# A change to a kernel

A Trainium2 kernel in raw Bass. Each change is traced through the code before it is run; then its result is given, and at the end why.

## The inputs

From the reference program:

~~~python
kernel_name = 'mk_flamingo_gated_d1_seqx_r2_c4f081'
~~~

The reference program's inputs, by name, type and shape:

~~~text
x: float32 [8, 100, 1024]
ctx_512: float32 [8, 722, 256]
g_xattn: float32 [1]
g_ffn: float32 [1]
L0_xattn_Wq: float32 [1024, 1024]
L0_xattn_Wkv_expand: float32 [2048, 256]
L0_xattn_Wout: float32 [1024, 1024]
L0_ffn_w1: float32 [4096, 1024]
L0_ffn_w2: float32 [1024, 4096]
~~~

## The kernel

This version passes the check below. Parts that the changes do not touch are left out, as marked.

~~~python
from contextlib import ExitStack
import concourse.bass as bass
from concourse import mybir
F32 = mybir.dt.float32
BF16 = mybir.dt.bfloat16
F8 = mybir.dt.float8e4
F16 = mybir.dt.float16
I16 = mybir.dt.int16
I32 = mybir.dt.int32
ALU = mybir.AluOpType
ACT = mybir.ActivationFunctionType
AX = mybir.AxisListType
P = 128
B, S, H = 8, 100, 1024
L = 256
HD = 64
F = 4096
N = B * S
HALF = N // 2
HB = B // 2
KC = H // P
LC = L // P
FC = F // P
LN_EPS = 1e-5
Q_EPS = 1e-5
Q_MAX = 127.0
NEG = -3.0e38
TINY = 1e-30
EXPONENT = 0x7F800000
TOP = 2.0 ** 14
XN_SCALE = 2.0 ** 10
NSTAGE = 4
NTILE = FC
NWI = 4
NJOB = 2 * KC
HG = 4
HSLOTS = FC + HG
LAG = 7
NGROUP = 4 * KC
def flamingo_layer(nc, x_tok, x_t, ctx_t, wq, wkv, wv, wout, w1, w2, g_attn, g_ffn, out_t):
    with ExitStack() as ctx:
        def sb(name, shape, dt):
            return ctx.enter_context(nc.sbuf_tensor(name, shape, dt))
        def sem(name):
            return ctx.enter_context(nc.semaphore(name))
        def sems(names):
            return [sem(name) for name in names.split()]
        region_x = sb("region_x", [P, KC * N], F32)
# ... lines 49 to 53 left out
        wv_all = region_aw[:, 0:LC * H]
# ... lines 55 to 74 left out
        NSM = 4
# ... lines 76 to 86 left out
        e_bc = stage[:, 0, 0:2 * HALF].rearrange("p (r t) -> p r t", r=2)
        region_i = sb("region_i", [P, NWI * H], I16)
        wint = region_i[:].rearrange("p (r m) -> p r m", r=NWI)
        hint = region_i[:, 0:2 * HALF].rearrange("p (r t) -> p r t", r=2)
        y_sb = region_i[:, 2 * HALF:6 * HALF].bitcast(F32).rearrange("p (r t) -> p r t", r=2)
        run4 = sb("run4", [P, HALF], F32)
        diag = sb("diag", [S, 2, HALF], F32)
        ident = sb("ident", [P, P], F32)
        ident_b = sb("ident_b", [P, P], BF16)
        ones = sb("ones", [P, P], F32)
        mask = sb("mask", [S, S], BF16)
        bn = sb("bn", [S, B, 2, 6], F32)
        mv = sb("mv", [S, B, 2], F32)
# ... lines 100 to 110 left out
        wm = sb("wm", [P, NJOB + 2], F32)
        wg = sb("wg", [P, NJOB + 2], F32)
        ws = sb("ws", [P, NJOB + 1], F32)
        wi = sb("wi", [P, NJOB + 1], F32)
        bank = [ctx.enter_context(nc.psum_tensor(f"bank{i}", [P, 512], F32)) for i in range(8)]
# ... lines 116 to 120 left out
        wkv_in = [sem(f"wkv_in{r}") for r in range(2)]
        wout_in = [sem(f"wout_in{r}") for r in range(3)]
        stage_in = [sem(f"stage_in{r}") for r in range(NSTAGE)]
        consts_made, dve_own, pool_own, act_own, gate_done = sems("consts_made dve_own pool_own act_own gate_done")
        ln1_act, ln1_var, ln1_sd, ln1_ready, x_normed = sems("ln1_act ln1_var ln1_sd ln1_ready x_normed")
        x_normed_pool, tr1_done, xn_hi, xn_lo = sems("x_normed_pool tr1_done xn_hi xn_lo")
        wv_in, v_wm, v_wg, v_ws, wm_done, wg_done, ws_done = sems("wv_in v_wm v_wg v_ws wm_done wg_done ws_done")
        w_hi, w_lo = sems("w_hi w_lo")
        proj_done, qk_out, v_out, scores_done, max_done = sems("proj_done qk_out v_out scores_done max_done")
        exp_done, rcp_done, normed, p_turned, pT_out, pv_done = sems("exp_done rcp_done normed p_turned pT_out pv_done")
        attn_out, attn_lo = sems("attn_out attn_lo")
        abs_done, sums_done, tot_done, scale_done, w_int = sems("abs_done sums_done tot_done scale_done w_int")
        w_quant, w_sign = sems("w_quant w_sign")
        o_done, x2_out, x2_turned, mean_done, xc_done = sems("o_done x2_out x2_turned mean_done xc_done")
        ln2_var, ln2_root, k_done, xi_done, xb_done = sems("ln2_var ln2_root k_done xi_done xb_done")
        xq_turned, xq_out, d_diag, d_done, d_out = sems("xq_turned xq_out d_diag d_done d_out")
        f1_done, f1_scaled, h_done, run_done, run_turned = sems("f1_done f1_scaled h_done run_done run_turned")
        se_diag, se_done, s_out, h_mul, h_int, hq_done = sems("se_diag se_done s_out h_mul h_int hq_done")
        f2_done, y_scaled, y_added = sems("f2_done y_scaled y_added")
        MEAN_SLOT = 14
        SUM_W1 = (0, "S", 0)
        slot_units = {-2: [(0, "K", 0), (0, "K", 1), (0, "V", 0), (0, "V", 1)], -1: [(0, "Q", 0), (0, "Q", 1)]}
        for c in range(1, KC):
            s = 4 * (c - 1)
            slot_units[s] = [(c, "K", 0), (c, "K", 1)]
            slot_units[s + 1] = [(c, "Q", 0)]
            slot_units[s + 2] = [(c, "Q", 1)]
            slot_units[s + 3] = [(c, "V", 0), (c, "V", 1)]
        slot_units[MEAN_SLOT].append(SUM_W1)
        slot_units[4 * (KC - 1)] = slot_units.pop(4 * (KC - 1) - 2)
        slot_units[4 * (KC - 1) - 2] = slot_units.pop(4 * (KC - 1) - 3)
        part_of_q = {}
        for c in range(1, KC):
            s = 4 * (c - 1)
            part_of_q[s, (c, "Q", 0)] = range(2)
            if c < KC - 1:
                part_of_q[s + 1, (c, "Q", 0)] = range(2, KC)
                part_of_q[s + 1, (c, "Q", 1)] = range(1)
                part_of_q[s + 2, (c, "Q", 1)] = range(1, KC)
            else:
                part_of_q[s + 1, (c, "Q", 0)] = range(2, 5)
                part_of_q[s + 2, (c, "Q", 0)] = range(5, KC)
        unit_order = [u for s in sorted(slot_units) for u in slot_units[s]]
        NUMBER = {u: n for n, u in enumerate(unit_order)}
        reader = {"K": qk_out, "Q": qk_out, "V": v_out, "S": scale_done}
        COPIED = {u: sum(reader[v[1]] is reader[u[1]] for v in unit_order[:n + 1]) for n, u in enumerate(unit_order)}
        HEAD_START = {29: 0, 30: 1, 31: 2}
        def unit_copied(e, unit):
            e.wait_ge(reader[unit[1]], COPIED[unit])
        def projected(e, unit):
            e.wait_ge(proj_done, NUMBER[unit] + 1)
        job_slot = {4 * (c - 2): c for c in range(2, KC)} | {9 + 2 * o: KC + o for o in range(KC)}
        ORDER = [0, 1] + [job_slot[t] for t in sorted(job_slot)]
        AT = {job: n for n, job in enumerate(ORDER)}
        def job_data(job):
            if job < KC:
                return wq_raw[:, job % 2], wq_p[:, job % 2], wq_in[job % 2], 16 * (job // 2 + 1)
            o = job - KC
            return wout_raw[:, o % 3], wout_p[:, :, o], wout_in[o % 3], 16 * (o // 3 + 1)
        NT = 4 * NTILE
        FIRST_ROUND = MEAN_SLOT + 1
        FFN_SLOT = 47
        def slot_of(n):
            p, k = divmod(n, NTILE)
            if p == 2:
                return 28 + k // 2 if k < 4 else 26 + k if k < 8 else 34 + (k - 8) * 10 // 24
            if p == 3:
                return FFN_SLOT - 2 + k // 2 if k < NSTAGE else FFN_SLOT + k - NSTAGE
            return (2 * k // 5, FIRST_ROUND + 2 * k // 5)[p]
        LOADS = (0, NTILE, 2 * NTILE - NSTAGE, 3 * NTILE - NSTAGE)
        def load_of(n):
            p, k = divmod(n, NTILE)
            return LOADS[p] + k - (NSTAGE if p % 2 else 0)
        def tile_of(k):
            return (k - NSTAGE) % NTILE
# ... lines 196 to 198 left out
        LAST_SLOT = slot_of(NT - 1)
        def tiles_rounded(s):
            return [n // (2 * NTILE) * NTILE + n % NTILE for n in tiles_of.get(s, []) if n // NTILE % 2]
        def stage_tile(n):
            return stage[:, load_of(n) % NSTAGE, :]
        def stage_wait(e, n):
            e.wait_ge(stage_in[load_of(n) % NSTAGE], 16 * (load_of(n) // NSTAGE + 1))
        def stage_free(e, n):
            load = load_of(n) - NSTAGE
            if load < 0:
                return
            w, i = divmod(load, 2 * NTILE - NSTAGE)
            if i < NTILE - NSTAGE:
                e.wait_ge(abs_done, w * NTILE + i + 1)
            else:
                e.wait_ge(w_int, w * NTILE + i - (NTILE - NSTAGE) + 1)
        def by_dve(t):
            return t % 2 == 0 and not NTILE + NSTAGE <= t < NTILE + 24
        def quantised(e, t):
            e.wait_ge(w_quant if by_dve(t) else w_sign, sum(by_dve(v) == by_dve(t) for v in range(t + 1)))
        def all_quantised(e, w):
            last = NTILE * (w + 1) - 1
            quantised(e, last)
            quantised(e, max(t for t in range(last) if by_dve(t) != by_dve(last)))
        def quantised_tile(t):
            w, k = divmod(t, NTILE)
            i = tile_of(k)
            return w1_q[:, i] if w == 0 else w2_q[:, i // 4, i % 4 * KC:(i % 4 + 1) * KC]
        AT_OUTPUT_DVE = {8: [("stats", 0)], 9: [("stats", 1), ("absmax", 0)], 10: [("stats", 2), ("absmax", 1)],
                         11: [("stats", 3), ("var", 0), ("absmax", 2)], 12: [("absmax", 3), ("scales", 0)],
                         13: [("sum", 1)]}
        AT_BLOCK_PE = {1: [("x2", 4)], 5: [("x2", 5)], 9: [("x2", 6)], 14: [("x2", 7)],
                       23: [("xq", 4)], 25: [("xq", 5)], 27: [("xq", 6)], 29: [("xq", 7)], 31: [("d", 1)]}
        AT_BLOCK_DVE = {2: [("stats", 4)], 5: [("absmax", 4)], 6: [("stats", 5)], 9: [("absmax", 5)],
# ... lines 233 to 235 left out
        AT_BLOCK_ACT = {3: [("centre", 4)], 7: [("centre", 5)], 11: [("centre", 6)], 15: [("centre", 7)],
                        18: [("round", 4)], 20: [("round", 5)], 22: [("round", 6)], 23: [("xq", 4)],
                        24: [("round", 7)], 25: [("xq", 5)], 27: [("xq", 6)], 29: [("xq", 7)], 31: [("d", 1)]}
        def h_slots(q, count=1):
            r = q % (HSLOTS + HG)
            return h_ring[:, r:r + count, :] if r < HSLOTS else h_more[:, r - HSLOTS:r - HSLOTS + count, :]
        block = ctx.enter_context(nc.Block())
        @block.sync
        def _(sp):
            def load_wq(c):
                if c >= 2:
                    sp.wait_ge(w_lo, AT[c - 2] + 1)
                sp.dma_start(wq_raw[:, c % 2], wq[c]).then_inc(wq_in[c % 2], 16)
            def load_wkv(c):
                if c >= 2:
                    projected(sp, (c - 2, "V", 1))
                sp.dma_start(wkv_sb[:, c % 2], wkv[c]).then_inc(wkv_in[c % 2], 16)
            def load_wout(o):
                if o >= 3:
                    sp.wait_ge(w_lo, AT[KC + o - 3] + 1)
                sp.dma_start(wout_raw[:, o % 3], wout[o]).then_inc(wout_in[o % 3], 16)
            def load_tile(n):
                p, k = divmod(n, NTILE)
                if p % 2 and k < NSTAGE:
                    return
                stage_free(sp, n)
                sp.dma_start(stage_tile(n), (w1, w2)[p // 2][tile_of(k) if p % 2 else k])\
                    .then_inc(stage_in[load_of(n) % NSTAGE], 16)
# ... lines 264 to 271 left out
            load_wkv(1)
            sp.dma_start(wv_all, wv).then_inc(wv_in, 16)
            sp.dma_start(gates[:, 0:1], g_attn).then_inc(g_in, 16)
            sp.dma_start(gates[:, 1:2], g_ffn).then_inc(g_in, 16)
# ... lines 276 to 303 left out
        def _(pool):
            pool.memset(ident[:], 0.0).then_inc(pool_own, 1)
            pool.memset(ident_b[:], 0.0).then_inc(pool_own, 1)
            pool.memset(mask[:], 0.0).then_inc(pool_own, 1)
            pool.memset(minus_half[:], -0.5).then_inc(pool_own, 1)
            pool.memset(ones[:], 1.0).then_inc(consts_made, 1)
            pool.wait_ge(pool_own, 4)
            for m in (ident, ident_b):
                pool.affine_select(out=m[:], in_=m[:], compare_op=ALU.not_equal, fill=1.0, base=0,
                                   pattern=[[-1, P]], channel_multiplier=1).then_inc(consts_made, 1)
            pool.affine_select(out=mask[:], in_=mask[:], compare_op=ALU.is_ge, fill=NEG, base=0,
                               pattern=[[-1, S]], channel_multiplier=1).then_inc(consts_made, 1)
            def round_tile(n):
                p, i = divmod(n, NTILE)
                t = p // 2 * NTILE + i
                stage_wait(pool, n)
                if i == 0:
                    pool.wait_ge(scale_done, p // 2 + 1)
                if t >= NWI:
                    quantised(pool, t - NWI)
                nc.gpsimd.tensor_scalar(wint[:, t % NWI, :], stage_tile(n), wtot[:, p // 2, 2:3], 0.0,
                                        ALU.mult, ALU.add).then_inc(w_int, 1)
            def spread_max(job):
                n = AT[job]
                pool.wait_ge(wm_done, n + 1)
                nc.gpsimd.partition_all_reduce(wg[:, job:job + 1], wm[:, job:job + 1], P,
                                               bass.bass_isa.ReduceOp.max).then_inc(wg_done, 1)
            def inverse_root(half, var, done):
                hs = slice(half * HB, (half + 1) * HB)
                pool.wait_ge(var, half + 1)
                nc.gpsimd.tensor_tensor(tiny[:, 2, hs], tiny[:, 0, hs], minus_half[:], ALU.pow).then_inc(done, 1)
            def ln1_norm(half):
                pool.wait_ge(ln1_ready, half + 1)
                for b in range(half * HB + 1, (half + 1) * HB, 2):
                    nc.gpsimd.tensor_scalar(x_rows[:, b, :], x_rows[:, b, :], tiny[:, 2, b:b + 1], tiny[:, 6, b:b + 1],
                                            ALU.mult, ALU.add).then_inc(x_normed_pool, 1)
            ln1_norm(0)
            spread_max(0)
            ln1_norm(1)
            spread_max(1)
            for s in range(LAST_SLOT + 1):
                if 1 <= s <= NGROUP:
                    g = s - 1
                    pool.wait_ge(rcp_done, g + 1)
                    nc.gpsimd.tensor_tensor(sm[:, g % NSM], sm[:, g % NSM],
                                            srcp[:, g % 2, :].to_broadcast([S, HB, S]), ALU.mult).then_inc(normed, 1)
                if s == 1:
                    pool.wait_ge(v_wm, 1)
                    nc.gpsimd.partition_all_reduce(wg[:, NJOB:NJOB + 2], wm[:, NJOB:NJOB + 2], P,
                                                   bass.bass_isa.ReduceOp.max).then_inc(v_wg, 1)
                if s in job_slot:
                    spread_max(job_slot[s])
                if s in (FFN_SLOT - 4, FFN_SLOT + 17):
                    inverse_root(s // FFN_SLOT, ln2_var, ln2_root)
                for n in tiles_of.get(s, []):
                    if n // NTILE % 2 == 1:
                        round_tile(n)
            for half in range(2):
                pool.wait_ge(s_out, half + 1)
                for j in range(FC):
                    q = half * FC + j
                    pool.wait_ge(h_done, q + 1)
                    h = h_slots(q)[:, 0]
                    nc.gpsimd.tensor_tensor(h, h, s_bc, ALU.mult).then_inc(h_mul, 1)
        @block.scalar
        def _(act):
            def root(dst, src):
                return nc.scalar.activation(dst, src, ACT.Sqrt)
            def ln1_sums(b):
                act.wait_ge(x_in[b], 16)
                if b > 1:
                    act.wait_ge(ln1_act, b // 2)
                nc.scalar.activation(scratch, x_rows[:, b, :], ACT.Copy, accum_out=sums[:, 0, b:b + 1])\
                    .then_inc(act_own, 1)
                act.wait_ge(act_own, b // 2 * 2 + 1)
                nc.scalar.mul(tiny[:, 7, b:b + 1], sums[:, 0, b:b + 1], -1.0 / H).then_inc(act_own, 1)
                act.wait_ge(act_own, b // 2 * 2 + 2)
                nc.scalar.activation(scratch, x_rows[:, b, :], ACT.Square, bias=tiny[:, 7, b:b + 1],
                                     accum_out=sums[:, 1, b:b + 1]).then_inc(ln1_act, 1)
            def ln1_root(half):
                act.wait_ge(ln1_var, half + 1)
                root(tiny[:, 1, half * HB:(half + 1) * HB], tiny[:, 0, half * HB:(half + 1) * HB]).then_inc(ln1_sd, 1)
            def copy_xn(m):
                half, c = divmod(m, KC)
                act.wait_ge(tr1_done, m + 1)
                nc.scalar.copy(xn_T[:, 0, c, half * HALF:(half + 1) * HALF], bank[3 + m % 5][:, 0:HALF])\
                    .then_inc(xn_hi, 1)
            def split_hi(job):
                raw, pair, _, _ = job_data(job)
                act.wait_ge(ws_done, AT[job] + 1)
                if 2 <= job < KC:
                    projected(act, (job - 2, "Q", 1))
                nc.scalar.activation(pair[:, 0], raw, ACT.Copy, scale=ws[:, job:job + 1]).then_inc(w_hi, 1)
            def copy_unit(c, kind, half):
                projected(act, (c, kind, half))
                if c >= 2:
                    act.wait_ge(scores_done, 4 * (c - 1))
                src = bank[NUMBER[c, kind, half] % 3][:, 0:HALF]
                t = slice(half * HALF, (half + 1) * HALF)
                if kind == "K":
                    nc.scalar.copy(k_T[:, c % 2, t], src).then_inc(qk_out, 1)
                else:
                    nc.scalar.activation(q_T[:, c % 2, t], src, ACT.Copy, scale=wi[:, c:c + 1]).then_inc(qk_out, 1)
            def sign_tile(t):
                act.wait_ge(w_int, t + 1)
                nc.scalar.activation(quantised_tile(t), wint[:, t % NWI, :].rearrange("p (k m) -> p k m", k=KC),
                                     ACT.Sign, saturate=False).then_inc(w_sign, 1)
            def abs_tile(n):
                p, i = divmod(n, NTILE)
                stage_wait(act, n)
                if n == 2 * NTILE:
                    all_quantised(act, 0)
                if n % NTILE:
                    act.wait_ge(abs_done, p // 2 * NTILE + i)
                nc.scalar.activation(wint[:, 0, :].bitcast(BF16), stage_tile(n), ACT.Abs, accum_out=wsum[:, p // 2, i:i + 1]).then_inc(abs_done, 1)
            act.wait_ge(consts_made, 4)
            root(tiny[:, 3, 0:1], ones[0:S, 0:1])
            ln1_sums(1)
# ... lines 422 to 440 left out
            for s in range(NGROUP + 3):
# ... lines 442 to 464 left out
                if 4 <= s < NGROUP + 3 and s % 2 == 0:
                    q = (s - 4) // 2
                    act.wait_ge(pv_done, 2 * q + 2)
                    if q == 0:
                        act.wait_ge(v_ws, 1)
                    nc.scalar.activation(attn_T[:, 0, q // 2, (q % 2) * HALF:(q % 2 + 1) * HALF], bank[7][:, 0:HALF],
                                         ACT.Copy, scale=ws[:, NJOB:NJOB + 1]).then_inc(attn_out, 1)
                if s - 2 in job_slot:
                    split_hi(job_slot[s - 2])
# ... lines 474 to 476 left out
            def centre(n):
                act.wait_ge(mean_done, n + 1)
                if n == 0:
                    act.wait_ge(pv_done, NGROUP)
                if n == HB:
                    act.wait_ge(xi_done, HB)
                for t in range(2):
                    ins = nc.scalar.activation(xc_rows[:, n % HB, t * 512:(t + 1) * 512],
                                               bank[3 + 2 * (n % 2) + t][0:S, :], ACT.Identity,
                                               bias=tiny[:, 7, n:n + 1])
                ins.then_inc(xc_done, 1)
            def round_x(n):
                act.wait_ge(k_done, n // HB + 1)
                if n >= 2:
                    act.wait_ge(xb_done, n - 1)
                nc.scalar.activation(xi_rows[:, n % 2, :], xc_rows[:, n % HB, :], ACT.Copy,
                                     scale=tiny[:, 5, n:n + 1]).then_inc(xi_done, 1)
            def copy_xq(n):
                act.wait_ge(xq_turned, n + 1)
                src = bank[7 - n % 2][:, 0:KC * S // 2].bitcast(BF16).rearrange("p (c t) -> p c t", c=KC)
                nc.scalar.copy(xq_T[:, :, n * S:(n + 1) * S], src).then_inc(xq_out, 1)
            def copy_d(half):
                act.wait_ge(d_done, half + 1)
                nc.scalar.copy(d_bc[:, half, :], bank[3][:, 0:HALF]).then_inc(d_out, 1)
            def gelu(half, j):
                q = half * FC + j
                act.wait_ge(f1_scaled, q + 1)
                if q >= HSLOTS + HG:
                    act.wait_ge(h_int, q - HSLOTS - HG + 1)
                elif q == HSLOTS:
                    act.wait_ge(w_int, 2 * NTILE)
                elif q == 0:
                    act.wait_ge(o_done, 2 * KC)
                nc.scalar.activation(h_slots(q)[:, 0], bank[q % 3][:, 0:HALF], ACT.Gelu).then_inc(h_done, 1)
            def round_h(q):
                act.wait_ge(h_mul, q + 1)
                if q == 0:
                    all_quantised(act, 1)
                if q >= 2:
                    act.wait_ge(hq_done, q - 1)
                nc.scalar.copy(hint[:, q % 2, :], h_slots(q)[:, 0]).then_inc(h_int, 1)
            def copy_s(half):
                act.wait_ge(se_done, half + 1)
                if half == 0:
                    act.wait_ge(w_int, 2 * NTILE)
                else:
                    act.wait_ge(h_mul, FC)
                nc.scalar.copy(s_bc, bank[3][:, 0:HALF])
                nc.scalar.copy(e_bc[:, half, :], bank[4][:, 0:HALF]).then_inc(s_out, 1)
# ... lines 526 to 555 left out
        def _(dve):
            count = [0]
            def link(ins):
                count[0] += 1
                ins.then_inc(dve_own, 1)
                dve.wait_ge(dve_own, count[0])
            def inv_root(hs):
                ve, r, t = (tiny[:, i, hs] for i in (0, 2, 3))
                link(nc.vector.tensor_tensor(t, r, r, ALU.mult))
                link(nc.vector.tensor_tensor(t, t, ve, ALU.mult))
                link(nc.vector.tensor_scalar(t, t, -0.5, 1.5, ALU.mult, ALU.add))
                link(nc.vector.tensor_tensor(r, r, t, ALU.mult))
            def largest(job):
                raw, _, arrived, value = job_data(job)
                dve.wait_ge(arrived, value)
                nc.vector.tensor_reduce(wm[:, job:job + 1], raw, AX.X, ALU.max, apply_absolute_value=True)\
                    .then_inc(wm_done, 1)
            def power_below(v):
                link(nc.vector.tensor_scalar(v, v, TINY, None, ALU.max))
                link(nc.vector.tensor_scalar(v.bitcast(I32), v.bitcast(I32), EXPONENT, None, ALU.bitwise_and))
            def scale(job):
                dve.wait_ge(wg_done, AT[job] + 1)
                g = wg[:, job:job + 1]
                power_below(g)
                link(nc.vector.reciprocal(ws[:, job:job + 1], g))
                if job < KC:
                    nc.vector.tensor_scalar(wi[:, job:job + 1], g, HD ** -0.5 / (TOP * XN_SCALE), None, ALU.mult)
                else:
                    if job == KC:
                        dve.wait_ge(gate_done, 1)
                    link(nc.vector.tensor_scalar(wi[:, job:job + 1], g, 1.0 / TOP, wi[:, NJOB:NJOB + 1],
                                                 ALU.mult, ALU.mult))
                    nc.vector.tensor_tensor(wi[:, job:job + 1], wi[:, job:job + 1], gt[:, 0:1], ALU.mult)
                nc.vector.tensor_scalar(ws[:, job:job + 1], ws[:, job:job + 1], TOP, None, ALU.mult).then_inc(ws_done, 1)
            def split_lo(job):
                raw, pair, _, _ = job_data(job)
                dve.wait_ge(w_hi, AT[job] + 1)
                nc.vector.scalar_tensor_tensor(pair[:, 1], raw, ws[:, job:job + 1], pair[:, 0],
                                               ALU.mult, ALU.subtract).then_inc(w_lo, 1)
            def v_magnitudes():
                dve.wait_ge(ctx_in, 16)
                dve.wait_ge(wv_in, 16)
                nc.vector.tensor_reduce(wm[:, NJOB:NJOB + 1], region_c[:], AX.X, ALU.max, apply_absolute_value=True)
                nc.vector.tensor_reduce(wm[:, NJOB + 1:NJOB + 2], wv_all, AX.X, ALU.max, apply_absolute_value=True)\
                    .then_inc(v_wm, 1)
            def attn_scale():
                dve.wait_ge(v_wg, 1)
                g = wg[:, NJOB:NJOB + 1]
                link(nc.vector.scalar_tensor_tensor(g, g, float(L), wg[:, NJOB + 1:NJOB + 2], ALU.mult, ALU.mult))
                power_below(g)
                link(nc.vector.reciprocal(ws[:, NJOB:NJOB + 1], g))
                nc.vector.tensor_scalar(wi[:, NJOB:NJOB + 1], g, 1.0 / TOP, None, ALU.mult)
                nc.vector.tensor_scalar(ws[:, NJOB:NJOB + 1], ws[:, NJOB:NJOB + 1], TOP, None, ALU.mult)\
                    .then_inc(v_ws, 1)
            def ln1_stats(b):
                dve.wait_ge(x_in[b], 16)
                for t in range(2):
                    last = nc.vector.bn_stats(bn[:, b, t, :], x_rows[:, b, t * 512:(t + 1) * 512])
                link(last)
                link(nc.vector.bn_aggr(mv[:, b, :], bn[:, b, :, :]))
            def ln1_norm(half):
                hs = slice(half * HB, (half + 1) * HB)
                even, odd = (slice(half * HB + i, (half + 1) * HB, 2) for i in range(2))
                nc.vector.tensor_scalar(tiny[:, 7, even], mv[:, even, 0], -1.0, None, ALU.mult)
                nc.vector.tensor_scalar(tiny[:, 0, even], mv[:, even, 1], LN_EPS, None, ALU.add)
                dve.wait_ge(ln1_act, HB // 2 * (half + 1))
                nc.vector.tensor_scalar(tiny[:, 0, odd], sums[:, 1, odd], 1.0 / H, LN_EPS, ALU.mult, ALU.add)\
                    .then_inc(ln1_var, 1)
                dve.wait_ge(ln1_sd, half + 1)
                link(nc.vector.reciprocal(tiny[:, 2, hs], tiny[:, 1, hs]))
                inv_root(hs)
                link(nc.vector.tensor_scalar(tiny[:, 2, hs], tiny[:, 2, hs], XN_SCALE, None, ALU.mult))
                nc.vector.tensor_tensor(tiny[:, 6, hs], tiny[:, 7, hs], tiny[:, 2, hs], ALU.mult).then_inc(ln1_ready, 1)
                for b in range(half * HB, (half + 1) * HB, 2):
                    nc.vector.tensor_scalar(x_rows[:, b, :], x_rows[:, b, :], tiny[:, 7, b:b + 1], tiny[:, 2, b:b + 1],
                                            ALU.add, ALU.mult).then_inc(x_normed, 1)
            def xn_low(m):
                half, c = divmod(m, KC)
                t = slice(half * HALF, (half + 1) * HALF)
                dve.wait_ge(xn_hi, m + 1)
                nc.vector.tensor_tensor(xn_T[:, 1, c, t], bank[3 + m % 5][:, 0:HALF], xn_T[:, 0, c, t], ALU.subtract)\
                    .then_inc(xn_lo, 1)
            def copy_v(c, half):
                u = NUMBER[c, "V", half]
                projected(dve, (c, "V", half))
                if c >= 2:
                    dve.wait_ge(pv_done, 4 * (c - 1))
                nc.vector.tensor_copy(v_rows[:, c % 2, half * HB:(half + 1) * HB, :],
                                      bank[u % 3][0:S, :].rearrange("p (b f) -> p b f", b=HB)).then_inc(v_out, 1)
            def clip_tile(t):
                dve.wait_ge(w_int, t + 1)
                nc.vector.tensor_scalar(quantised_tile(t), wint[:, t % NWI, :].rearrange("p (k m) -> p k m", k=KC),
                                        1.0, -1.0, ALU.min, ALU.max, saturate=False).then_inc(w_quant, 1)
            def sum_columns(w):
                dve.wait_ge(abs_done, NTILE * (w + 1))
                nc.vector.tensor_reduce(wtot[:, w, 0:1], wsum[:, w, :], AX.X, ALU.add).then_inc(sums_done, 1)
            def finish_scale(w):
                if w == 0:
                    projected(dve, SUM_W1)
                else:
                    dve.wait_ge(tot_done, 1)
                src = bank[NUMBER[SUM_W1] % 3 if w == 0 else 5]
                link(nc.vector.tensor_scalar(wtot[:, w, 1:2], src[:, 0:1], 1.0 / (F * H), Q_EPS,
                                             ALU.mult, ALU.max))
                link(nc.vector.reciprocal(wtot[:, w, 2:3], wtot[:, w, 1:2]))
                nc.vector.tensor_scalar(wtot[:, w, 3:4], wtot[:, w, 1:2], 1.0 / Q_MAX, None, ALU.mult)\
                    .then_inc(scale_done, 1)
            ln1_stats(0)
            ln1_stats(2)
            largest(0)
            ln1_norm(0)
            ln1_stats(4)
            scale(0)
            for m in range(3):
                xn_low(m)
            ln1_stats(6)
# ... lines 672 to 682 left out
            def attn_low(q):
                dve.wait_ge(attn_out, q + 1)
                c, t = q // 2, slice(q % 2 * HALF, (q % 2 + 1) * HALF)
                nc.vector.scalar_tensor_tensor(attn_T[:, 1, c, t], bank[7][:, 0:HALF], ws[:, NJOB:NJOB + 1],
                                               attn_T[:, 0, c, t], ALU.mult, ALU.subtract).then_inc(attn_lo, 1)
            def invert_sums(g):
                dve.wait_ge(exp_done, g + 1)
                if g >= 2:
                    dve.wait_ge(normed, g - 1)
                nc.vector.reciprocal(srcp[:, g % 2, :], ssum[:, g % 2, :]).then_inc(rcp_done, 1)
            for s in range(NGROUP):
# ... lines 694 to 705 left out
                    attn_low((s - 5) // 2)
                if s == MEAN_SLOT + 1:
                    finish_scale(0)
                for c, kind, half in slot_units.get(s, []):
                    if kind == "V":
                        copy_v(c, half)
                if s == 0:
                    v_magnitudes()
                if s == 2:
                    attn_scale()
                if s in job_slot:
                    largest(job_slot[s])
                if s - 1 in job_slot:
                    scale(job_slot[s - 1])
                if s - 3 in job_slot:
                    split_lo(job_slot[s - 3])
                if s == MEAN_SLOT - 1:
                    sum_columns(0)
            invert_sums(NGROUP - 1)
            def gated_add(u):
                half, o = divmod(u, KC)
                dve.wait_ge(o_done, u + 1)
                if u < KC and u % 2 == 0:
                    dve.wait_ge(xT_in[u // 2], 16)
                x2 = x2_T[:, o, half * HALF:(half + 1) * HALF]
                nc.vector.scalar_tensor_tensor(x2, bank[u % 3][:, 0:HALF], wi[:, KC + o:KC + o + 1], x2,
                                               ALU.mult, ALU.add)\
                    .then_inc(x2_out, 1)
            def ln2_stats(n):
                dve.wait_ge(x2_turned, n + 1)
                for t in range(2):
                    last = nc.vector.bn_stats(bn[:, n, t, :], bank[3 + 2 * (n % 2) + t][0:S, :])
                link(last)
                link(nc.vector.bn_aggr(mv[:, n, :], bn[:, n, :, :]))
                nc.vector.tensor_scalar(tiny[:, 7, n:n + 1], mv[:, n, 0:1], -1.0, None, ALU.mult).then_inc(mean_done, 1)
            def ln2_absmax(n):
                dve.wait_ge(xc_done, n + 1)
                link(nc.vector.tensor_reduce(tiny[:, 4, n:n + 1], xc_rows[:, n % HB, :], AX.X, ALU.max,
                                             apply_absolute_value=True))
            def ln2_var_step(half):
                hs = slice(half * HB, (half + 1) * HB)
                nc.vector.tensor_scalar(tiny[:, 0, hs], mv[:, hs, 1], LN_EPS, None, ALU.add).then_inc(ln2_var, 1)
            def ln2_scales(half):
                hs = slice(half * HB, (half + 1) * HB)
# ... lines 750 to 760 left out
            def spread(r, v):
                return nc.vector.tensor_tensor(diag[:, r, :].rearrange("p (b k) -> p b k", b=HB),
                                               ident[0:S, 0:S].unsqueeze(1).to_broadcast([S, HB, S]),
                                               v.to_broadcast([S, HB, S]), ALU.mult)
            def cast_x(n):
                dve.wait_ge(xi_done, n + 1)
                if n >= 2:
                    dve.wait_ge(xq_turned, n - 1)
                nc.vector.tensor_copy(xb_rows[:, n % 2, :], xi_rows[:, n % 2, :]).then_inc(xb_done, 1)
# ... lines 770 to 786 left out
            def scale_block(q):
                dve.wait_ge(f1_done, q + 1)
                if q % FC == 0:
                    dve.wait_ge(d_out, q // FC + 1)
                nc.vector.tensor_tensor(bank[q % 3][:, 0:HALF], bank[q % 3][:, 0:HALF], d_bc[:, q // FC, :], ALU.mult)\
                    .then_inc(f1_scaled, 1)
            def run_max(g):
                dve.wait_ge(h_done, HG * (g + 1))
                h = h_slots(HG * g, HG).rearrange("p j t -> p t j")
                if g % (FC // HG) == 0:
                    if g:
                        dve.wait_ge(run_turned, 1)
                    nc.vector.tensor_reduce(run, h, AX.X, ALU.max, apply_absolute_value=True).then_inc(run_done, 1)
                else:
                    link(nc.vector.tensor_reduce(run4[:], h, AX.X, ALU.max, apply_absolute_value=True))
                    dve.wait_ge(run_done, g)
                    nc.vector.tensor_tensor(run, run, run4[:], ALU.max).then_inc(run_done, 1)
            def cast_h(q):
                dve.wait_ge(h_int, q + 1)
                half, j = divmod(q, FC)
                if q == 0:
                    dve.wait_ge(xq_turned, B)
                if q == FC:
                    dve.wait_ge(f1_done, 2 * FC)
                nc.vector.tensor_copy(hq[half][:, j, :], hint[:, q % 2, :]).then_inc(hq_done, 1)
# ... lines 812 to 857 left out
        def _(pe):
            def turn_x(half):
                pe.wait_ge(consts_made, 4)
                pe.wait_ge(x_normed, HB // 2 * (half + 1))
                pe.wait_ge(x_normed_pool, HB // 2 * (half + 1))
                for c in range(KC):
                    m = half * KC + c
                    if m >= 5:
                        pe.wait_ge(xn_lo, m - 4)
                    for b in range(HB):
                        last = nc.tensor.transpose(bank[3 + m % 5][:, b * S:(b + 1) * S],
                                                   x_rows[:, half * HB + b, c * P:(c + 1) * P], ident[0:S, 0:S])
                    last.then_inc(tr1_done, 1)
            def split_product(out, w, x, ks, first, final):
                for k in ks:
                    wk = [w[:, p, k * P:(k + 1) * P] for p in range(2)]
                    xk = [x[:, p, k] for p in range(2)]
                    for n, (a, b) in enumerate(((0, 0), (0, 1), (1, 0))):
                        last = nc.tensor.matmul(out, wk[a], xk[b], start=(k == first and n == 0),
                                                stop=(k == final and n == 2))
                return last
            def project(c, kind, half, ks=range(KC)):
                u = NUMBER[c, kind, half]
                if u >= 3 and 0 in ks:
                    unit_copied(pe, unit_order[u - 3])
                w = wkv_sb[:, c % 2]
                t = slice(half * HALF, (half + 1) * HALF)
                if kind in "KV":
                    pe.wait_ge(wkv_in[c % 2], 16 * (c // 2 + 1))
                    if c == 0:
                        pe.wait_ge(ctx_in, 16)
                if kind == "S":
                    last = total(0)
                elif kind == "K":
                    for k in range(LC):
                        last = nc.tensor.matmul(bank[u % 3][:, 0:HALF], w[:, k, :], ctx_sb[:, k, t],
                                                start=(k == 0), stop=(k == LC - 1))
                elif kind == "V":
                    for b in range(HB):
                        n = half * HB + b
                        for k in range(LC):
                            last = nc.tensor.matmul(bank[u % 3][0:S, b * P:(b + 1) * P],
                                                    ctx_sb[:, k, n * S:(n + 1) * S], w[:, LC + k, :],
                                                    start=(k == 0), stop=(k == LC - 1))
                else:
                    pe.wait_ge(w_lo, AT[c] + 1)
                    if c == 0:
                        pe.wait_ge(xn_lo, KC * (half + 1))
                    last = split_product(bank[u % 3][:, 0:HALF], wq_p[:, c % 2], xn_T[:, :, :, t], ks, 0, KC - 1)
                if KC - 1 in ks:
                    last.then_inc(proj_done, 1)
# ... lines 909 to 923 left out
            def turn_p(g):
                pe.wait_ge(normed, g + 1)
                if g >= 2:
                    pe.wait_ge(pT_out, g - 1)
                for b in range(HB):
                    last = nc.tensor.transpose(bank[5 + g % 2][0:S, b * S:(b + 1) * S], sm[:, g % NSM, b, :],
                                               ident[0:S, 0:S])
                last.then_inc(p_turned, 1)
            def weigh_v(g):
                c, half, h = g // 4, g // 2 % 2, g % 2
                pe.wait_ge(pT_out, g + 1)
                unit_copied(pe, (c, "V", half))
                if h == 0 and g:
                    pe.wait_ge(attn_lo, g // 2)
                for b in range(HB):
                    last = nc.tensor.matmul(bank[7][HD * h:HD * (h + 1), b * S:(b + 1) * S],
                                            v_rows[:, c % 2, half * HB + b, HD * h:HD * (h + 1)],
                                            pT[:, g % 2, b * S:(b + 1) * S], start=True, stop=True)
                last.then_inc(pv_done, 1)
            def total(w):
                pe.wait_ge(sums_done, w + 1)
                out = bank[NUMBER[SUM_W1] % 3 if w == 0 else 5]
                return nc.tensor.matmul(out[:, 0:1], ones[:], wtot[:, w, 0:1], start=True, stop=True)
            def out_proj(u, ks=range(KC)):
                half, o = divmod(u, KC)
                if 0 in ks:
                    pe.wait_ge(w_lo, NJOB)
                    if u < 3:
                        pe.wait_ge(v_out, 2 * KC)
                        pe.wait_ge(qk_out, 4 * KC)
                    else:
                        pe.wait_ge(x2_out, u - 2)
# ... lines 956 to 960 left out
            def turn_x2(n):
# ... lines 962 to 968 left out
                if n == HB + 1:
                    pe.wait_ge(scale_done, 2)
                for c in range(KC):
                    last = nc.tensor.transpose(bank[3 + 2 * (n % 2) + c // 4][0:S, c % 4 * P:(c % 4 + 1) * P],
                                               x2_T[:, c, n * S:(n + 1) * S], ident[:])
                last.then_inc(x2_turned, 1)
            def turn_xq(n):
                pe.wait_ge(xb_done, n + 1)
                if n == 0:
                    pe.wait_ge(attn_lo, 2 * KC)
                if n >= 2:
                    pe.wait_ge(xq_out, n - 1)
                out = bank[7 - n % 2][:, 0:KC * S // 2].bitcast(BF16)
                for c in range(KC):
                    last = nc.tensor.transpose(out[:, c * S:(c + 1) * S], xb_rows[:, n % 2, c * P:(c + 1) * P],
                                               ident_b[0:S, 0:S])
                last.then_inc(xq_turned, 1)
            def spread_d(half):
                pe.wait_ge(d_diag, half + 1)
                pe.wait_ge(xc_done, HB * (half + 1) - 1)
                nc.tensor.matmul(bank[3][:, 0:HALF], ones[0:S, :], diag[:, 0, :], start=True, stop=True)\
                    .then_inc(d_done, 1)
# ... lines 991 to 1005 left out
            def turn_run(half):
                pe.wait_ge(run_done, FC // HG * (half + 1))
                pe.wait_ge((d_out, s_out)[half], 2 - half)
                for b in range(HB):
                    last = nc.tensor.transpose(bank[3][0:S, b * P:(b + 1) * P], run[:, b * S:(b + 1) * S], ident[:])
                last.then_inc(run_turned, 1)
            def spread_se(half):
                pe.wait_ge(se_diag, 2 * half + 2)
                nc.tensor.matmul(bank[3][:, 0:HALF], ones[0:S, :], diag[:, 0, :], start=True, stop=True)
                nc.tensor.matmul(bank[4][:, 0:HALF], ones[0:S, :], diag[:, 1, :], start=True, stop=True)\
                    .then_inc(se_done, 1)
            def output(u):
# ... lines 1018 to 1025 left out
                for k in range(FC):
                    if o == 0:
                        pe.wait_ge(hq_done, FC * half + k + 1)
                    last = nc.tensor.matmul(bank[q % 3][:, 0:HALF], w2_q[:, o, k, :], hq[half][:, k, :],
                                            start=(k == 0), stop=(k == FC - 1))
                    if u == 1 and k == KC:
                        spread_se(1)
                last.then_inc(f2_done, 1)
            project(0, "K", 0)
            project(0, "K", 1)
            turn_x(0)
            project(0, "V", 0)
            project(0, "V", 1)
            project(0, "Q", 0)
            turn_x(1)
            project(0, "Q", 1)
            for s in range(NGROUP + 3):
                if s < NGROUP:
                    scores(s)
                for unit in slot_units.get(s, []):
                    project(*unit, part_of_q.get((s, unit), range(KC)))
                for (at, unit), ks in part_of_q.items():
                    if at == s and KC - 1 not in ks:
                        project(*unit, ks)
# ... lines 1050 to 1083 left out
def kernel(x, ctx_512, g_xattn, g_ffn, L0_xattn_Wq, L0_xattn_Wkv_expand, L0_xattn_Wout, L0_ffn_w1, L0_ffn_w2):
# ... lines 1085 to 1087 left out
    def a(v):
        return np.asarray(v)
    x, ctxs = a(x), a(ctx_512)
    def tiles(w):
        o, i = w.shape
        return w.reshape(o // P, P, i // P, P).transpose(0, 3, 2, 1)
# ... lines 1094 to 1111 left out
    aps = [nc.dram_tensor(k, v.shape, mybir.dt.from_np(v.dtype), kind="ExternalInput").ap() for k, v in arrays.items()]
    out = nc.dram_tensor("out_t", (KC, P, N), F32, kind="ExternalOutput").ap()
# ... lines 1114 to 1118 left out
~~~

## The check

Each version is built for the chip and then run in the instruction-level simulator with its race detector on. The run must end, and the outputs must be finite and agree with the reference within bounds. A version can fail by a data race, a semaphore race, a deadlock, NaN or inf, wrong values, a read of memory that it has not written, or a refusal by the build. The simulator fills memory that was never written with NaN and refuses most reads of bytes that still belong to an earlier tile. The race detector takes semaphore waits and drains, with what follows from them, as order. Queue order serves between TensorE's matmuls and transposes, except in the row-tile case below; on another engine it does not order a compute instruction's write after an earlier compute instruction's read, whatever the distance. It also counts as data races, when nothing orders them, two engines on one PSUM bank and 32-partition quadrant, reads included; two matmuls from different row tiles of one tiling mode into one bank and quadrant; and two Pool instructions in which different Q7 cores both read or both write the same 16 partitions, the cores being counted from each operand's start partition. A wait on an engine's compute instruction covers its earlier compute instructions. Most reads of SBUF or PSUM bytes last written under another tensor's name are refused, padding included.

## Change 1, to the kernel above

~~~diff
--- before.py
+++ after.py
@@ -90,7 +90,9 @@
         hint = region_i[:, 0:2 * HALF].rearrange("p (r t) -> p r t", r=2)
         y_sb = region_i[:, 2 * HALF:6 * HALF].bitcast(F32).rearrange("p (r t) -> p r t", r=2)
         run4 = sb("run4", [P, HALF], F32)
-        diag = sb("diag", [S, 2, HALF], F32)
+        region_d = sb("region_d", [P, 2 * HALF], F32)
+        diag = region_d[0:S, :].rearrange("p (r t) -> p r t", r=2)
+        peaks = region_d[:, 0:2 * P].rearrange("p (r m) -> p r m", r=2)
         ident = sb("ident", [P, P], F32)
         ident_b = sb("ident_b", [P, P], BF16)
         ones = sb("ones", [P, P], F32)
@@ -124,7 +126,7 @@
         consts_made, dve_own, pool_own, act_own, gate_done = sems("consts_made dve_own pool_own act_own gate_done")
         ln1_act, ln1_var, ln1_sd, ln1_ready, x_normed = sems("ln1_act ln1_var ln1_sd ln1_ready x_normed")
         x_normed_pool, tr1_done, xn_hi, xn_lo = sems("x_normed_pool tr1_done xn_hi xn_lo")
-        wv_in, v_wm, v_wg, v_ws, wm_done, wg_done, ws_done = sems("wv_in v_wm v_wg v_ws wm_done wg_done ws_done")
+        wv_in, v_ws, peaks_made, peak_found, ws_done = sems("wv_in v_ws peaks_made peak_found ws_done")
         w_hi, w_lo = sems("w_hi w_lo")
         proj_done, qk_out, v_out, scores_done, max_done = sems("proj_done qk_out v_out scores_done max_done")
         exp_done, rcp_done, normed, p_turned, pT_out, pv_done = sems("exp_done rcp_done normed p_turned pT_out pv_done")
@@ -139,7 +141,10 @@
         f2_done, y_scaled, y_added = sems("f2_done y_scaled y_added")
         MEAN_SLOT = 14
         SUM_W1 = (0, "S", 0)
-        slot_units = {-2: [(0, "K", 0), (0, "K", 1), (0, "V", 0), (0, "V", 1)], -1: [(0, "Q", 0), (0, "Q", 1)]}
+        MAX_V = (NJOB, "M", 0)
+        job_slot = {4 * (c - 2): c for c in range(2, KC)} | {9 + 2 * o: KC + o for o in range(KC)}
+        slot_units = {-2: [(0, "K", 0), (0, "K", 1), (0, "M", 0), (0, "V", 0), (0, "V", 1)],
+                      -1: [(0, "Q", 0), (1, "M", 0), (0, "Q", 1)]}
         for c in range(1, KC):
             s = 4 * (c - 1)
             slot_units[s] = [(c, "K", 0), (c, "K", 1)]
@@ -149,6 +154,9 @@
         slot_units[MEAN_SLOT].append(SUM_W1)
         slot_units[4 * (KC - 1)] = slot_units.pop(4 * (KC - 1) - 2)
         slot_units[4 * (KC - 1) - 2] = slot_units.pop(4 * (KC - 1) - 3)
+        slot_units[2] = [MAX_V] + slot_units[2]
+        for s, job in job_slot.items():
+            slot_units[s + 1] = [(job, "M", 0)] + slot_units.get(s + 1, [])
         part_of_q = {}
         for c in range(1, KC):
             s = 4 * (c - 1)
@@ -162,14 +170,13 @@
                 part_of_q[s + 2, (c, "Q", 0)] = range(5, KC)
         unit_order = [u for s in sorted(slot_units) for u in slot_units[s]]
         NUMBER = {u: n for n, u in enumerate(unit_order)}
-        reader = {"K": qk_out, "Q": qk_out, "V": v_out, "S": scale_done}
+        reader = {"K": qk_out, "Q": qk_out, "V": v_out, "S": scale_done, "M": peak_found}
         COPIED = {u: sum(reader[v[1]] is reader[u[1]] for v in unit_order[:n + 1]) for n, u in enumerate(unit_order)}
         HEAD_START = {29: 0, 30: 1, 31: 2}
         def unit_copied(e, unit):
             e.wait_ge(reader[unit[1]], COPIED[unit])
         def projected(e, unit):
             e.wait_ge(proj_done, NUMBER[unit] + 1)
-        job_slot = {4 * (c - 2): c for c in range(2, KC)} | {9 + 2 * o: KC + o for o in range(KC)}
         ORDER = [0, 1] + [job_slot[t] for t in sorted(job_slot)]
         AT = {job: n for n, job in enumerate(ORDER)}
         def job_data(job):
@@ -323,11 +330,6 @@
                     quantised(pool, t - NWI)
                 nc.gpsimd.tensor_scalar(wint[:, t % NWI, :], stage_tile(n), wtot[:, p // 2, 2:3], 0.0,
                                         ALU.mult, ALU.add).then_inc(w_int, 1)
-            def spread_max(job):
-                n = AT[job]
-                pool.wait_ge(wm_done, n + 1)
-                nc.gpsimd.partition_all_reduce(wg[:, job:job + 1], wm[:, job:job + 1], P,
-                                               bass.bass_isa.ReduceOp.max).then_inc(wg_done, 1)
             def inverse_root(half, var, done):
                 hs = slice(half * HB, (half + 1) * HB)
                 pool.wait_ge(var, half + 1)
@@ -338,21 +340,13 @@
                     nc.gpsimd.tensor_scalar(x_rows[:, b, :], x_rows[:, b, :], tiny[:, 2, b:b + 1], tiny[:, 6, b:b + 1],
                                             ALU.mult, ALU.add).then_inc(x_normed_pool, 1)
             ln1_norm(0)
-            spread_max(0)
             ln1_norm(1)
-            spread_max(1)
             for s in range(LAST_SLOT + 1):
                 if 1 <= s <= NGROUP:
                     g = s - 1
                     pool.wait_ge(rcp_done, g + 1)
                     nc.gpsimd.tensor_tensor(sm[:, g % NSM], sm[:, g % NSM],
                                             srcp[:, g % 2, :].to_broadcast([S, HB, S]), ALU.mult).then_inc(normed, 1)
-                if s == 1:
-                    pool.wait_ge(v_wm, 1)
-                    nc.gpsimd.partition_all_reduce(wg[:, NJOB:NJOB + 2], wm[:, NJOB:NJOB + 2], P,
-                                                   bass.bass_isa.ReduceOp.max).then_inc(v_wg, 1)
-                if s in job_slot:
-                    spread_max(job_slot[s])
                 if s in (FFN_SLOT - 4, FFN_SLOT + 17):
                     inverse_root(s // FFN_SLOT, ln2_var, ln2_root)
                 for n in tiles_of.get(s, []):
@@ -568,13 +562,19 @@
             def largest(job):
                 raw, _, arrived, value = job_data(job)
                 dve.wait_ge(arrived, value)
-                nc.vector.tensor_reduce(wm[:, job:job + 1], raw, AX.X, ALU.max, apply_absolute_value=True)\
-                    .then_inc(wm_done, 1)
+                link(nc.vector.tensor_reduce(wm[:, job:job + 1], raw, AX.X, ALU.max, apply_absolute_value=True))
+                nc.vector.tensor_scalar(peaks[:, 0, :], ident[:], wm[:, job:job + 1], None, ALU.mult)\
+                    .then_inc(peaks_made, 1)
+            def find_peak(unit, first, count):
+                projected(dve, unit)
+                src = bank[NUMBER[unit] % 3][:, 0:count * P].rearrange("p (r m) -> p r m", r=count)
+                nc.vector.tensor_reduce(wg[:, first:first + count], src, AX.X, ALU.max).then_inc(peak_found, 1)
+                unit_copied(dve, unit)
             def power_below(v):
                 link(nc.vector.tensor_scalar(v, v, TINY, None, ALU.max))
                 link(nc.vector.tensor_scalar(v.bitcast(I32), v.bitcast(I32), EXPONENT, None, ALU.bitwise_and))
             def scale(job):
-                dve.wait_ge(wg_done, AT[job] + 1)
+                find_peak((job, "M", 0), job, 1)
                 g = wg[:, job:job + 1]
                 power_below(g)
                 link(nc.vector.reciprocal(ws[:, job:job + 1], g))
@@ -596,10 +596,14 @@
                 dve.wait_ge(ctx_in, 16)
                 dve.wait_ge(wv_in, 16)
                 nc.vector.tensor_reduce(wm[:, NJOB:NJOB + 1], region_c[:], AX.X, ALU.max, apply_absolute_value=True)
-                nc.vector.tensor_reduce(wm[:, NJOB + 1:NJOB + 2], wv_all, AX.X, ALU.max, apply_absolute_value=True)\
-                    .then_inc(v_wm, 1)
+                link(nc.vector.tensor_reduce(wm[:, NJOB + 1:NJOB + 2], wv_all, AX.X, ALU.max,
+                                             apply_absolute_value=True))
+                for r in range(2):
+                    last = nc.vector.tensor_scalar(peaks[:, r, :], ident[:], wm[:, NJOB + r:NJOB + r + 1], None,
+                                                   ALU.mult)
+                last.then_inc(peaks_made, 1)
             def attn_scale():
-                dve.wait_ge(v_wg, 1)
+                find_peak(MAX_V, NJOB, 2)
                 g = wg[:, NJOB:NJOB + 1]
                 link(nc.vector.scalar_tensor_tensor(g, g, float(L), wg[:, NJOB + 1:NJOB + 2], ALU.mult, ALU.mult))
                 power_below(g)
@@ -662,6 +666,7 @@
                     .then_inc(scale_done, 1)
             ln1_stats(0)
             ln1_stats(2)
+            dve.wait_ge(consts_made, 4)
             largest(0)
             ln1_norm(0)
             ln1_stats(4)
@@ -713,10 +718,10 @@
                     v_magnitudes()
                 if s == 2:
                     attn_scale()
+                if s - 1 in job_slot:
+                    scale(job_slot[s - 1])
                 if s in job_slot:
                     largest(job_slot[s])
-                if s - 1 in job_slot:
-                    scale(job_slot[s - 1])
                 if s - 3 in job_slot:
                     split_lo(job_slot[s - 3])
                 if s == MEAN_SLOT - 1:
@@ -888,6 +893,11 @@
                         pe.wait_ge(ctx_in, 16)
                 if kind == "S":
                     last = total(0)
+                elif kind == "M":
+                    pe.wait_ge(peaks_made, COPIED[c, kind, half])
+                    count = 2 if c == NJOB else 1
+                    last = nc.tensor.matmul(bank[u % 3][:, 0:count * P], ones[:], region_d[:, 0:count * P],
+                                            start=True, stop=True)
                 elif kind == "K":
                     for k in range(LC):
                         last = nc.tensor.matmul(bank[u % 3][:, 0:HALF], w[:, k, :], ctx_sb[:, k, t],
@@ -1033,11 +1043,13 @@
                 last.then_inc(f2_done, 1)
             project(0, "K", 0)
             project(0, "K", 1)
+            project(0, "M", 0)
             turn_x(0)
             project(0, "V", 0)
             project(0, "V", 1)
             project(0, "Q", 0)
             turn_x(1)
+            project(1, "M", 0)
             project(0, "Q", 1)
             for s in range(NGROUP + 3):
                 if s < NGROUP:
~~~

### Trace

1. Hunks in diff order.
- `diag` becomes a view of `region_d` [P, 800] F32. `peaks` is a view of its first 256 columns.
- `wm_done`, `wg_done`, `v_wm`, `v_wg` go; `peaks_made`, `peak_found` come.
- `MAX_V` and "M" units enter `slot_units`; `job_slot` moves up.
- MAX_V goes first in slot 2, and each job's M goes first in slot s+1.
- `reader` gains "M". Unit numbers shift, and banks u % 3 with them.
- Pool loses `spread_max` and the V all-reduce.
- DVE: `largest` builds a diagonal in `peaks[:, 0]`, `find_peak` reads the bank, and `v_magnitudes` builds two diagonals.
- `dve.wait_ge(consts_made, 4)` is added before `largest(0)`.
- `scale` is moved before `largest` within a slot.
- PE: an "M" branch multiplies `ones` by `region_d`. Two direct calls are added.

2. Arithmetic and operands. `ones` [128,128] F32 is stationary and `region_d[:, 0:128]` F32 moving, so out[m, n] is the sum over k of diag(wm)[k, n], that is wm[n], on all 128 rows. The max along X is then the global maximum in every partition. Two diagonals give 256 fp32 columns, 1 KiB, inside one 2 KiB bank. `ident` is 128 wide, and one PSUM input on the DVE is legal. All 128 rows of the columns read are written by `tensor_scalar`, under the name `region_d`. `ident` is complete at consts_made 4, which the new DVE wait covers. Growth is small: an [S, 800] tensor already reserved its bytes on every partition.

3. Unit numbers. Slot -2: K0=0, K1=1, M0=2, V0=3, V1=4. Slot -1: Q0=5, M1=6, Q1=7. Slot 0: K=8, K=9. Slot 1: M2=10, Q0=11. Slot 2: MAX_V=12, Q1=13. Slot 3: V=14, 15. Do partial Q units collide in banks? At slot 0, Q0 (11, bank 2) waits for unit 8 (bank 2) to be copied. At slot 1, M2 (10, bank 1) waits for unit 7; then Q1 part (13, bank 1) waits for unit 10, peak_found. The banks hold. proj_done rises in the order M2, Q0, MAX_V, Q1, as numbered, since only the last part increments it.

4. Middle and late slots. Slot 9 has M4 and slot 10 has M8 ahead of Q1 of c=3. Slot 24 starts with M15 and K, K; then Q0 at 26, V at 27, Q1 at 28. `out_proj` for u < 3 waits v_out 16 and qk_out 32; no M follows slot 24, and DVE peak reads at slot 24 precede the V copies at 27 that v_out counts. The final banks are free.

5. Which peaks_made value does each M wait for? `pe.wait_ge(peaks_made, COPIED[c, kind, half])`, where COPIED counts M units in unit order: M0=1, M1=2, M2=3 (slot 1), MAX_V=4 (slot 2), M3=5. So the DVE would have to produce in that same order.

6. DVE production order. `largest(0)` gives 1; `largest(1)`, partly in left-out lines, gives 2. In the slot loop at s=0 the printed order is `if s == 0: v_magnitudes()`, then attn_scale (not at 0), then `if s - 1 in job_slot` (-1, no), then `if s in job_slot: largest(job_slot[s])`. job_slot[4 * (2 - 2)] = job_slot[0] = 2, so 0 is in job_slot. `v_magnitudes` therefore makes increment 3 and `largest(2)` makes increment 4. The unit order has job 2 as 3 and V as 4: the two are swapped.

7. Following that: M2 on PE at slot 1 waits peaks_made >= 3, which V's diagonals already satisfy. It then reads `region_d[:, 0:128]`. `largest(2)` writes `peaks[:, 0, :]`, those same bytes, and signals only 4. Does another wait on PE cover `largest(2)`? M2's bank wait is qk_out for unit 7, ScalarE. Slot 0 waits for unit copies 5, 6 and 8, and w_lo 2 with earlier work. The first wait that depends on the DVE beyond slot 0 is the partial Q1 after M2, on peak_found 3. `scores(1)` is left out; its DVE waits in slot 1 can scarcely cover `largest(2)`, though this is not visible. In the other direction, `largest(2)` waits `wq_in[0]` >= 32, which needs w_lo for job 0, and its own link. Neither waits for a PE read after V's increment. So PE read and DVE write are unordered.

8. Even were they ordered, one buffer is wrong. V's `peaks[:, 0]` is written at slot 0 and overwritten by `largest(2)` before MAX_V (slot 2, waits 4) reads 256 columns. MAX_V then pairs job 2's diagonal with wv's maximum, so the ctx magnitude is lost from the attention scale. If M2 reads early, job 2's scale comes from ctx's maximum. Values may suffer or may be softened by the power-of-two scaling; that is secondary.

9. Later reuse of `peaks[:, 0]`. At slot 4, `largest(3)` comes after `attn_scale` at slot 2, whose `find_peak` waited proj_done 13, so that read is over. At slot 12, `scale(9)` (job 9 at slot 11) precedes `largest(5)` at slot 12. At slot 9, `scale(4)` from slot 8 precedes `largest(8)`. The moved line closes these. Slot 0 is the only place with two producers before a reader.

10. Start-up hang? `scale(0)` waits proj_done 3. PE issues K0, K1, M0 with no bank wait at u=2, and peaks_made 1 exists. M1 stands after Q0 and turn_x(1), which need split_lo(0) and xn_lo up to 11. Where `scale(1)` stands on the DVE is in left-out lines, so this cannot be settled. Did removed Pool waits order anything else? `wm_done` and `v_wm` guarded only wm and wg, now used within the DVE; `link` covers wm, and `unit_copied(dve, unit)` covers wg.

11. `diag` later reuses the bytes in the FFN phase. Its DVE writes follow the last `find_peak` at slot 24, which waited for the PE read.

12. Weighing. The certain fault on the printed lines is the swapped order at slot 0: M2's read of `region_d` is released one increment early and meets the write of `largest(2)` with nothing between them. A hang at start-up rests on unseen lines, and wrong values would come later. The forecast is a data race on `region_d` between TensorE and VectorE.

Verdict before the run: it fails with a data race (chance of passing: 4 in 100).

### Result

The version failed with a data race.

~~~text
RaceCondition: Single-core race (core 0)
WRITE(region_d) without proper synchronization with prior op READ(region_d) which is PE instruction #161, but this WRITE is only synchronized with PE instructions through #142.
Prior Instruction I-3646 :  PE Matmult wait:S[peaks_made]>=3 out=[dt.float32@bank1_set:[[512, 128], [1, 128]]] in=[dt.float32@region_d_set:[[800, 128], [1, 128]], dt.float32@ones_set:[[128, 128], [1, 128]]] start_tensor_calc=True stop_tensor_calc=True tile_size=(128, 128) tile_position=(0, 0)  update:S[proj_done]++1
Current Instruction I-2183 : DVE TensorScalarPtr wait:S[dve_own]>=31 out=[dt.float32@region_d_set:[[800, 128], [1, 128]]] in=[dt.float32@ident_set:[[128, 128], [1, 128]], dt.float32@wm_set+2:[[18, 128], [1, 1]]] op0=AluOpType.mult reverse0=False op1=AluOpType.bypass reverse1=False apply_transpose=False is_tensor_scalar_addr=False is_scalar_tensor_tensor=False is_tensor_tensor_scan=False negate_second_output=False  update:S[peaks_made]++1
~~~

## Trying a fix

Steps 6 to 8 found this fault. PE #161 is M2, released at peaks_made>=3 by V's diagonals; the DVE write, with wm_set+2, is largest(2). One repair is to make job 2's diagonal first and V's only after scale(2) has waited for M2.

~~~diff
--- before.py
+++ after.py
@@ -715,10 +715,10 @@
                     if kind == "V":
                         copy_v(c, half)
-                if s == 0:
-                    v_magnitudes()
                 if s == 2:
                     attn_scale()
                 if s - 1 in job_slot:
                     scale(job_slot[s - 1])
+                if s == 1:
+                    v_magnitudes()
                 if s in job_slot:
                     largest(job_slot[s])
~~~

largest(2) now makes increment 3. scale(2) waits for M2 before V's diagonals make increment 4, and attn_scale waits for MAX_V before largest(3) writes. The counts match the unit order, and v_ws is still signalled at slot 2. M2 needs nothing from v_magnitudes, so the move closes no visible cycle of waits. The remaining risk lies in left-out lines and in a second fault beyond slot 1; a pass is more likely than not. Chance of passing: 86 in 100.

The patched version passed the check.

The pass confirms that with `if s == 1: v_magnitudes()` behind `scale(job_slot[s - 1])` the producers of `peaks` follow the unit order, and the check found no other fault once they do; the patched version was not run on a chip. The patch cures the fault and keeps the whole change. It gives up making V's diagonals in slot 0, before job 2's unit is read.

## Why change 1 failed

A count says how many producers have finished, not which one, so one buffer behind one count needs the producers in the readers' order and each read finished before the next write. The Trainium skill's architecture page gives the ground: engines run in parallel, and unsynchronised access to the same memory is a real hazard.

Before the change each job had its own column of `wm`, and V had `v_wm` apart from `wm_done`, so the slot 0 order was harmless.

On a chip the failing version would be harmed too. PE may read ctx's maximum, the first of V's two diagonals, for job 2, and by the code `MAX_V` reads job 2's diagonal where ctx's should be, whatever the timing (not run).

The trace in hindsight. Steps 5 to 7 decided it and hold: the wait values, the DVE's slot 0 order, then the search for a wait covering the PE read. Step 7 left the unseen `scores(1)` open. The message settles it: the read is the prior operation, so no wait on PE held M2 back until `largest(2)` had written, and "synchronized with PE instructions through #142" shows that no wait on the DVE covers the read. Step 10 left a start-up hang open because of left-out lines; the patched version changes nothing there and runs to the end, so there is none. Step 8's second fault, ctx's diagonal lost before `MAX_V` reads it, never showed in a run of its own; in the patched version nothing writes `peaks` between `v_magnitudes` and `attn_scale`.

To carry over. When several producers share one buffer and one counting semaphore, and the consumer's wait values come from a computed order, list the producer's actual issue order beside that order. Also check that each reader is waited for before the next producer writes.
